# Two-layer graph network (attention layer, then degree-normalised layer) in raw Bass: five hand-synchronised engine streams, windowed edge gathers, one-hot matmul aggregation

A Trainium2 kernel in raw Bass, reviewed for correctness before it was run.

## The reference

~~~python
import numpy as np
import jax
import jax.numpy as jnp
def _softmax(x, axis=-1):
    return jax.nn.softmax(x, axis=axis)
def _gelu(x):
    return jax.nn.gelu(x, approximate=True)
def _silu(x):
    return jax.nn.silu(x)
def _sigmoid(x):
    return jax.nn.sigmoid(x)
def _layernorm(x, axis=-1, eps=1e-05):
    m = jnp.mean(x, axis=axis, keepdims=True)
    v = jnp.var(x, axis=axis, keepdims=True)
    return (x - m) / jnp.sqrt(v + eps)
def _scatter_add(tgt, idx, src, axis=0):
    return tgt.at[idx].add(src)
def _segment_sum(src, seg, n):
    return jax.ops.segment_sum(src, seg, n)
kernel_name = 'mk_gnn_preln_d2_gnn_r8_421809'
def setup_inputs(seed: int=0):
    np.random.seed(seed)
    _w = jnp.asarray
    def _rec_inputs():
        import jax
        import jax.numpy as jnp
        _gk = jax.random.key(seed)
        x = -0.0002117 + 1 * jax.random.normal(jax.random.fold_in(_gk, 1), (6250, 256), jnp.float32)
        src = jax.random.randint(jax.random.fold_in(_gk, 2), (200000,), 0, 6250, jnp.int32)
        dst = jax.random.randint(jax.random.fold_in(_gk, 3), (200000,), 0, 6250, jnp.int32)
        _o = jnp.argsort(dst, stable=True)
        src = src[_o]
        dst = dst[_o]
        return (x, src, dst)
    x, src, dst = _rec_inputs()
    def _L0_gnn_setup():
        import jax, jax.numpy as jnp
        import numpy as np
        N_NODES = 12500
        N_EDGES = 400000
        IN_F = 256
        OUT_F = 256
        NEG_SLOPE = 0.2
        key = jax.random.key(seed)
        ks = jax.random.split(key, 8)
        x = jax.random.normal(ks[0], (N_NODES, IN_F), dtype=jnp.float32)
        Wv = jax.random.normal(ks[1], (IN_F, OUT_F), dtype=jnp.float32) / np.sqrt(IN_F)
        bv = jnp.zeros((OUT_F,), dtype=jnp.float32)
        wq = jax.random.normal(ks[2], (OUT_F,), dtype=jnp.float32) / np.sqrt(OUT_F)
        bq = jnp.zeros((), dtype=jnp.float32)
        wk = jax.random.normal(ks[3], (OUT_F,), dtype=jnp.float32) / np.sqrt(OUT_F)
        bk = jnp.zeros((), dtype=jnp.float32)
        src = jax.random.randint(ks[4], (N_EDGES,), 0, N_NODES, dtype=jnp.int32)
        dst = jax.random.randint(ks[5], (N_EDGES,), 0, N_NODES, dtype=jnp.int32)
        return {'x': x, 'Wv': Wv, 'bv': bv, 'wq': wq, 'bq': bq, 'wk': wk, 'bk': bk, 'src': src, 'dst': dst}
    _L0_gnn_all = _L0_gnn_setup()
    _L0_gnn_in = {k: v for k, v in _L0_gnn_all.items() if k in ('Wv', 'bv', 'wq', 'bq', 'wk', 'bk')}
    del _L0_gnn_all
    def _L1_gnn_setup():
        import jax, jax.numpy as jnp
        import numpy as np
        N_NODES = 3125
        N_EDGES = 50000
        D = 256
        key = jax.random.key(seed)
        k1, k2, k3, k4, k5 = jax.random.split(key, 5)
        feat = jax.random.normal(k1, (N_NODES, D), dtype=jnp.float32)
        src = jax.random.randint(k2, (N_EDGES,), 0, N_NODES, dtype=jnp.int32)
        dst = jax.random.randint(k3, (N_EDGES,), 0, N_NODES, dtype=jnp.int32)
        a = float(np.sqrt(6.0 / (D + D)))
        W1 = jax.random.uniform(k4, (D, D), minval=-a, maxval=a, dtype=jnp.float32)
        W2 = jax.random.uniform(k5, (D, D), minval=-a, maxval=a, dtype=jnp.float32)
        b = jnp.zeros((D,), dtype=jnp.float32)
        return {'feat': feat, 'W1': W1, 'W2': W2, 'b': b, 'src': src, 'dst': dst}
    _L1_gnn_all = _L1_gnn_setup()
    _L1_gnn_in = {k: v for k, v in _L1_gnn_all.items() if k in ('W1', 'W2', 'b')}
    del _L1_gnn_all
    return {'x': x, 'src': src, 'dst': dst, 'L0_gnn_Wv': _L0_gnn_in['Wv'], 'L0_gnn_bv': _L0_gnn_in['bv'], 'L0_gnn_wq': _L0_gnn_in['wq'], 'L0_gnn_bq': _L0_gnn_in['bq'], 'L0_gnn_wk': _L0_gnn_in['wk'], 'L0_gnn_bk': _L0_gnn_in['bk'], 'L1_gnn_W1': _L1_gnn_in['W1'], 'L1_gnn_W2': _L1_gnn_in['W2'], 'L1_gnn_b': _L1_gnn_in['b']}
def reference(x, src, dst, L0_gnn_Wv, L0_gnn_bv, L0_gnn_wq, L0_gnn_bq, L0_gnn_wk, L0_gnn_bk, L1_gnn_W1, L1_gnn_W2, L1_gnn_b):
    import jax
    import jax.numpy as jnp
    def _L0_gnn_ref(x, Wv, bv, wq, bq, wk, bk, src, dst):
        import jax, jax.numpy as jnp
        import numpy as np
        N_NODES = 12500
        N_EDGES = 400000
        IN_F = 256
        OUT_F = 256
        NEG_SLOPE = 0.2
        n = x.shape[0]
        h = x @ Wv + bv
        q = h @ wq + bq
        k = h @ wk + bk
        e = q[src] + k[dst]
        c = jnp.where(e > 0, e, NEG_SLOPE * e)
        m = jax.ops.segment_max(c, dst, num_segments=n)
        ex = jnp.exp(c - m[dst])
        s = jax.ops.segment_sum(ex, dst, num_segments=n)
        attn = ex / s[dst]
        msg = h[src] * attn[:, None]
        out = jax.ops.segment_sum(msg, dst, num_segments=n)
        return out
    def _L1_gnn_ref(feat, W1, W2, b, src, dst):
        import jax, jax.numpy as jnp
        import numpy as np
        N_NODES = 3125
        N_EDGES = 50000
        D = 256
        n = feat.shape[0]
        ones = jnp.ones(src.shape[0], dtype=feat.dtype)
        out_deg = jnp.maximum(jax.ops.segment_sum(ones, src, num_segments=n), 1.0)
        in_cnt = jax.ops.segment_sum(ones, dst, num_segments=n)
        t1 = feat @ W1
        msg = t1[src] + feat[src] * feat[dst] @ W2
        scale = jnp.sqrt(out_deg[src]) * jnp.sqrt(out_deg[dst])
        msg = msg / scale[:, None]
        agg = jax.ops.segment_sum(msg, dst, num_segments=n)
        embed = jnp.where(in_cnt[:, None] > 0, t1 + agg, jnp.zeros_like(t1))
        embed = embed + b
        embed = jax.nn.leaky_relu(embed, negative_slope=0.01)
        norm = jnp.linalg.norm(embed, axis=1, keepdims=True)
        embed = embed / jnp.maximum(norm, 1e-12)
        return embed
    h = jnp.maximum(_layernorm(x, axis=-1), 0.0)
    x = x + _L0_gnn_ref(h, L0_gnn_Wv, L0_gnn_bv, L0_gnn_wq, L0_gnn_bq, L0_gnn_wk, L0_gnn_bk, src, dst)
    h = jnp.maximum(_layernorm(x, axis=-1), 0.0)
    x = x + _L1_gnn_ref(h, L1_gnn_W1, L1_gnn_W2, L1_gnn_b, src, dst)
    return x
_drawn_inputs = setup_inputs
def setup_inputs(seed=0):
    import zlib
    import numpy as np
    out = dict(_drawn_inputs(seed))
    spreads = {'L0_gnn_bv': (0.0, 0.1), 'L1_gnn_b': (0.0, 2.0)}
    factors = {'L0_gnn_wk': 2.81, 'L1_gnn_W2': 2.819}
    for name, (base, spread) in spreads.items():
        noise = np.random.default_rng([zlib.crc32(name.encode()), seed]).standard_normal(out[name].shape)
        drawn = base * np.exp(spread * noise) if base else spread * noise
        out[name] = jnp.asarray(drawn.astype(out[name].dtype))
    for name, factor in factors.items():
        out[name] = (out[name] * factor).astype(out[name].dtype)
    return out
~~~

## The kernel

A first version; none has passed the check yet.

The kernel runs both pre-norm graph layers in one launch. It finds where each block of 125 destination nodes starts in the sorted edge list, then streams windows of 4352 edges per block. Source rows are gathered by indirect DMA and summed per destination with one-hot or softmax-weighted matmuls, keeping a running maximum for the attention. Out-degrees come from a bf16 one-hot histogram spread over the blocks of layer 0. Layer 1 factors the message sum so that W1 and W2 are applied once per block.

~~~python
import concourse.bass as bass
from concourse import mybir
from contextlib import ExitStack
N, D, E = 6250, 256, 200000
P = 125
NB = N // P
T = 34
TC = T // 2
WIN = T * 128
RMAX = -(-E // WIN)
TW = 264
ONE, QC, RS = D, D + 1, D
EC = E // P
SPL = 160
NS = E // SPL
HT = EC // NB
BIG = 1e28
NODST = 7000.0
MAGIC = 12582912.0
def gnn(nc, x, src, dst, Wv, bv, wq, bq, wk, bk, W1, W2, b1, out):
    f32, bf16, i32, u32, u8 = mybir.dt.float32, mybir.dt.bfloat16, mybir.dt.int32, mybir.dt.uint32, mybir.dt.uint8
    ALU, ACT, AX = mybir.AluOpType, mybir.ActivationFunctionType, mybir.AxisListType
    edges = nc.dram_tensor("edges", (E + WIN, 2), i32).ap()
    splits = nc.dram_tensor("splits", (NS,), f32).ap()
    startd = nc.dram_tensor("startd", (NB + 1,), f32).ap()
    wind = nc.dram_tensor("wind", (1, RMAX * NB), i32).ap()
    tab0 = nc.dram_tensor("tab0", (N, TW), f32).ap()
    tab1 = nc.dram_tensor("tab1", (N, TW), f32).ap()
    x1d = nc.dram_tensor("x1d", (N, D), f32).ap()
    ctx = ExitStack()
    with ctx:
        def sb(name, shape, dt=f32):
            return ctx.enter_context(nc.sbuf_tensor(name, shape, dt))
        def pb(name, shape, dt=f32):
            return ctx.enter_context(nc.psum_tensor(name, shape, dt))
        def sem(name):
            return ctx.enter_context(nc.semaphore(name))
        rows = [sb(f"rows{h}", [128, T, TW]) for h in range(2)]
        wts = [sb(f"wts{h}", [128, T, P]) for h in range(2)]
        acc = sb("acc", [P, NB, D + 1])
        edge = [sb(f"edge{h}", [128, T, 2], i32) for h in range(2)]
        ndl = [sb(f"ndl{h}", [128, T]) for h in range(2)]
        oh_lo_m = sb("oh_lo_m", [P, HT * P], bf16)
        oh_lo = oh_lo_m[:].rearrange("p (t s) -> p t s", s=P)
        oh_hi = sb("oh_hi", [P, HT, NB], bf16)
        src_lo = sb("src_lo", [P, EC], u8)
        src_hi = sb("src_hi", [P, EC], u8)
        slot_i = sb("slot_i", [128, 128], i32)
        slot = sb("slot", [128, 128])
        slot_b = sb("slot_b", [128, 128], bf16)
        part_i = sb("part_i", [128, 1], i32)
        part = sb("part", [128, 1])
        ident = sb("ident", [128, 128])
        ones = sb("ones", [128, 128])
        base_i = sb("base_i", [128, NB], i32)
        base = sb("base", [128, NB])
        thr = sb("thr", [128, 1])
        first = sb("first", [128, RMAX + 1])
        later = sb("later", [128, RMAX + 1])
        rstep_i = sb("rstep_i", [1, RMAX + 1], i32)
        rstep = sb("rstep", [1, RMAX + 1])
        Wv_s = sb("Wv_s", [128, 2, D])
        W1_s = sb("W1_s", [128, 2, D])
        W2_s = sb("W2_s", [128, 2, D])
        bv_s, wq_s, wk_s, b1_s = (sb(n, [P, D]) for n in ("bv_s", "wq_s", "wk_s", "b1_s"))
        bqk = sb("bqk", [P, 2])
        mv = sb("mv", [P, NB, 2])
        rstd = sb("rstd", [P, NB])
        nmr = sb("nmr", [P, NB])
        rstd1 = sb("rstd1", [P, NB])
        nmr1 = sb("nmr1", [P, NB])
        kcol = sb("kcol", [P, NB])
        mcol = sb("mcol", [P, NB])
        outdeg = sb("outdeg", [P, NB])
        sod = sb("sod", [P, NB])
        rso = sb("rso", [P, NB])
        filled = sb("filled", [P, NB])
        stats = sb("stats", [P, NB, 6])
        hn = [sb(f"hn{h}", [P, D]) for h in range(2)]
        hT = [sb(f"hT{h}", [128, 4, P]) for h in range(2)]
        trow = [sb(f"trow{h}", [P, TW]) for h in range(2)]
        junk = sb("junk", [P, D])
        xt = [sb(f"xt{h}", [P, D]) for h in range(2)]
        x1t = [sb(f"x1t{h}", [P, D]) for h in range(2)]
        U, F = x1t, hn
        y = [sb(f"y{h}", [P, D]) for h in range(2)]
        qm = sb("qm", [128, 3, P])
        dk = sb("dk", [P, P])
        dm = sb("dm", [P, P])
        sm = sb("sm", [P, 12])
        spl_s = sb("spl_s", [P, EC // SPL])
        cnt = sb("cnt", [NB + 1, 6])
        chunk = sb("chunk", [NB + 1, SPL], i32)
        chunk_f = sb("chunk_f", [NB + 1, SPL])
        chunk_i = sb("chunk_i", [NB + 1, 1], u32)
        st_row = sb("st_row", [1, NB + 1])
        gap = sb("gap", [1, NB])
        rnd_f = sb("rnd_f", [1, RMAX + 4])
        rnd = sb("rnd", [1, 1], i32)
        padi = sb("padi", [128, T, 2], i32)
        win = wts[1][0:1, :, :].rearrange("p a b -> p (a b)")[:, 0:RMAX * NB].bitcast(i32)
        spl_b = oh_lo_m[0:NB + 1, 0:2 * NS].bitcast(f32)
        srcs = wts[0][0:P, :, :].rearrange("p a b -> p (a b)")[:, 0:EC].bitcast(i32)
        dsts = wts[0][0:P, :, :].rearrange("p a b -> p (a b)")[:, EC:2 * EC].bitcast(i32)
        pairs = wts[1][0:P, :, :].rearrange("p a b -> p (a b)")[:, 0:2 * EC].bitcast(i32) \
            .rearrange("p (e c) -> p e c", c=2)
        tmp_hi = rows[0][0:P, :, :].rearrange("p a b -> p (a b)")[:, T * TW - EC:T * TW]
        tmp_lo = rows[1][0:P, :, :].rearrange("p a b -> p (a b)")[:, T * TW - EC:T * TW]
        XH = NB // 2
        xs = [rows[h][0:P, :, :].rearrange("p a b -> p (a b)")[:, 0:XH * D]
              .rearrange("p (t d) -> p t d", d=D) for h in range(2)]
        ps_q = pb("ps_q", [128, 512])
        ps_b = pb("ps_b", [128, 2, 256])
        ps_h = pb("ps_h", [128, 512])
        ps_a = [pb(f"ps_a{h}", [128, 512]) for h in range(2)]
        ps_t = pb("ps_t", [128, 4, 128])
        ps_o = pb("ps_o", [128, 512])
        names = """edges_in consts_in x_in0 x_in1 xhalf iotas dve_iota pairs_made pairs_out pads_made split_made
            split_out split_in chunk_at chunk_in start_made start_out start_in windows_made windows_out lohi
            pre_std pre_rstd pre_scaled hn_made hn_T hT_made h_ps h_row pre_tab
            edge_in0 edge_in1 ndl_made0 ndl_made1 sq_made0 sq_made1 got00 got01 got10 got11
            used00 used01 used10 used11 half_max qT_made dk_made dm_made kb_made mb_made
            e_made0 e_made1 w_made0 w_made1 corr_in corr_made acc_made0 acc_made1
            oh_made hist_ps hist_made x_in_l0 x_in_l1 x1_made0 x1_made1 std1_in std1_made
            scaled1 f_made0 f_made1 f_out0 f_out1 x1_out0 x1_out1 deg_made sod_made rs_made rs_out
            eq_made x1_in0 x1_in1 f2_made0 f2_made1 up_made upT_made upT_copied o_ps o_read ss_made norm_made
            y_out0 y_out1 y_made0 y_made1 settled dve_c pool_c""".split()
        S = {n: sem(n) for n in names}
        def flat(t):
            return t.rearrange("p a b -> p (a b)")
        def over_tiles(col, n, w):
            return col.unsqueeze(1).to_broadcast([col.shape[0], n, w])
        def over_slots(col, n, w):
            return col.unsqueeze(2).to_broadcast([col.shape[0], n, w])
        def settle(eng):
            eng.sem_inc(S["settled"], 1)
        def rounds(eng):
            return eng.value_load(rnd[0:1, 0:1], min_val=1, max_val=RMAX)
        block = ctx.enter_context(nc.Block())
        @block.sync
        def _(sp):
            sp.dma_start(dsts, dst.rearrange("(p e) -> p e", p=P)).then_inc(S["edges_in"], 16)
            sp.dma_start(srcs, src.rearrange("(p e) -> p e", p=P)).then_inc(S["edges_in"], 16)
            xv = x.rearrange("(t p) d -> p t d", p=P)
            for h in range(2):
                sp.dma_start(xs[h], xv[:, h * XH:(h + 1) * XH, :]).then_inc(S[f"x_in{h}"], 16)
            sp.wait_ge(S["split_made"], 1)
            sp.dma_start(splits.rearrange("(p s) -> p s", p=P), spl_s[:]).then_inc(S["split_out"], 16)
            sp.wait_ge(S["split_out"], 16)
            sp.dma_start(spl_b, splits.unsqueeze(0).to_broadcast([NB + 1, NS])).then_inc(S["split_in"], 16)
            sp.wait_ge(S["pairs_made"], 1)
            sp.dma_start(edges[0:E, :].rearrange("(p e) c -> p e c", p=P), pairs).then_inc(S["pairs_out"], 16)
            sp.wait_ge(S["pads_made"], 1)
            sp.dma_start(edges[E:E + WIN, :].rearrange("(p e) c -> p e c", p=128), padi[:]).then_inc(S["pairs_out"], 16)
            sp.wait_ge(S["start_made"], 1)
            sp.dma_start(startd.unsqueeze(1), cnt[:, 4:5]).then_inc(S["start_out"], 16)
            sp.wait_ge(S["start_out"], 16)
            sp.dma_start(st_row[:], startd.unsqueeze(0)).then_inc(S["start_in"], 16)
            sp.wait_ge(S["pairs_out"], 32)
            sp.wait_ge(S["windows_made"], 1)
            sp.dma_start(wind, win).then_inc(S["windows_out"], 16)
            with sp.Fori(0, XH) as p:
                for h in range(2):
                    sp.wait_ge(S["h_row"], 2 * p + h + 1)
                    sp.dma_start(tab0[bass.ds((2 * p + h) * P, P), :], trow[h][:]).then_inc(S["pre_tab"], 16)
            sp.wait_ge(S["windows_out"], 16)
            R = rounds(sp)
            sp.wait_ge(S["pre_tab"], 16 * NB)
            with sp.Fori(0, R) as r:
                with sp.Fori(0, XH) as p:
                    k = r * XH + p
                    for h in range(2):
                        e0 = sp.value_load(wind[0:1, bass.ds(r * NB + 2 * p + h, 1)], min_val=0, max_val=E)
                        sp.wait_ge(S[f"got{h}1"], k * TC * 16)
                        sp.wait_ge(S[f"ndl_made{h}"], k)
                        sp.dma_start(edge[h][:], edges[bass.ds(e0, WIN), :].rearrange("(p e) c -> p e c", p=128)) \
                            .then_inc(S[f"edge_in{h}"], 16)
                        sp.wait_ge(S[f"x1_made{h}"], k)
                        sp.dma_start(xt[h][:], x[bass.ds((2 * p + h) * P, P), :]).then_inc(S[f"x_in_l{h}"], 16)
            KR = R * XH
            for h in range(2):
                sp.wait_ge(S[f"x1_out{h}"], KR * 16)
            sp.wait_ge(S["f_out0"], KR * 16)
            sp.wait_ge(S["f_out1"], KR * 16)
            sp.wait_ge(S["rs_made"], 1)
            with nc.allow_non_contiguous_dma(reason="one column of the table"):
                sp.dma_start(tab1.rearrange("(t p) c -> p t c", p=P)[:, :, RS:RS + 1], rso[:].unsqueeze(2)) \
                    .then_inc(S["rs_out"], 16)
            with sp.Fori(0, R) as r:
                with sp.Fori(0, XH) as p:
                    k = r * XH + p + KR
                    for h in range(2):
                        e0 = sp.value_load(wind[0:1, bass.ds(r * NB + 2 * p + h, 1)], min_val=0, max_val=E)
                        sp.wait_ge(S[f"got{h}1"], k * TC * 16)
                        sp.wait_ge(S[f"ndl_made{h}"], k)
                        sp.dma_start(edge[h][:], edges[bass.ds(e0, WIN), :].rearrange("(p e) c -> p e c", p=128)) \
                            .then_inc(S[f"edge_in{h}"], 16)
                        sp.wait_ge(S[f"y_made{h}"], r * XH + p)
                        sp.dma_start(xt[h][:], x1d[bass.ds((2 * p + h) * P, P), :]).then_inc(S[f"x1_in{h}"], 16)
            for h in range(2):
                sp.wait_ge(S[f"y_out{h}"], KR * 16)
            settle(sp)
        @block.gpsimd
        def _(pool):
            nc.gpsimd.iota(slot_i[:], [[1, 128]], base=0, channel_multiplier=0).then_inc(S["iotas"], 1)
            nc.gpsimd.iota(part_i[:], [[0, 1]], base=0, channel_multiplier=1).then_inc(S["iotas"], 1)
            nc.gpsimd.iota(base_i[:], [[P, NB]], base=0, channel_multiplier=0).then_inc(S["iotas"], 1)
            nc.gpsimd.iota(rstep_i[:], [[WIN, RMAX + 1]], base=0, channel_multiplier=0).then_inc(S["iotas"], 1)
            nc.gpsimd.memset(ones[:], 1.0).then_inc(S["iotas"], 1)
            nc.gpsimd.memset(later[:, 0:1], 0.0).then_inc(S["iotas"], 1)
            nc.gpsimd.memset(later[:, 1:RMAX + 1], 1.0).then_inc(S["iotas"], 1)
            nc.gpsimd.memset(first[:, 0:1], 1.0).then_inc(S["iotas"], 1)
            nc.gpsimd.memset(first[:, 1:RMAX + 1], 0.0).then_inc(S["iotas"], 1)
            nc.gpsimd.memset(outdeg[:], 0.0).then_inc(S["iotas"], 1)
            nc.gpsimd.memset(mcol[:], -1e30).then_inc(S["iotas"], 1)
            for h in range(2):
                nc.gpsimd.memset(trow[h][:, D:TW], 0.0).then_inc(S["pool_c"], 1)
                pool.wait_ge(S["pool_c"], h + 1)
                nc.gpsimd.memset(trow[h][:, ONE:ONE + 1], 1.0).then_inc(S["iotas"], 1)
            nc.gpsimd.memset(padi[:, :, 0:1], 0).then_inc(S["pool_c"], 1)
            nc.gpsimd.memset(padi[:, :, 1:2].bitcast(f32), NODST).then_inc(S["pool_c"], 1)
            pool.wait_ge(S["pool_c"], 4)
            pool.sem_inc(S["pads_made"], 1)
            nc.gpsimd.memset(acc[:], 0.0).then_inc(S["iotas"], 1)
            pool.wait_ge(S["edges_in"], 32)
            nc.gpsimd.tensor_scalar(tmp_hi, srcs, 0.5, 1.0 / P, ALU.add, ALU.mult).then_inc(S["pool_c"], 1)
            pool.wait_ge(S["pool_c"], 5)
            nc.gpsimd.tensor_scalar(tmp_hi, tmp_hi, -0.5, None, ALU.add).then_inc(S["pool_c"], 1)
            pool.wait_ge(S["pool_c"], 6)
            nc.gpsimd.tensor_scalar(tmp_hi, tmp_hi, MAGIC, None, ALU.add).then_inc(S["pool_c"], 1)
            pool.wait_ge(S["pool_c"], 7)
            nc.gpsimd.tensor_scalar(tmp_hi, tmp_hi, -MAGIC, None, ALU.add).then_inc(S["pool_c"], 1)
            pool.wait_ge(S["pool_c"], 8)
            nc.gpsimd.tensor_copy(src_hi[:], tmp_hi).then_inc(S["lohi"], 1)
            nc.gpsimd.tensor_scalar(tmp_lo, tmp_hi, -float(P), None, ALU.mult).then_inc(S["lohi"], 1)
            pool.wait_ge(S["chunk_at"], 1)
            nc.gpsimd.indirect_dma_start(chunk[:], None, dst.rearrange("(a b) -> a b", b=1),
                                         bass.IndirectOffsetOnAxis(chunk_i[:], 0)).then_inc(S["chunk_in"], 16)
            pool.wait_ge(S["lohi"], 3)
            pool.wait_ge(S["pre_tab"], 16 * NB)
            pool.wait_ge(S["windows_made"], 1)
            R = rounds(pool)
            for layer in range(2):
                table = (tab0, tab1)[layer]
                if layer:
                    pool.wait_ge(S["rs_out"], 16)
                with pool.Fori(0, R) as r:
                    with pool.Fori(0, XH) as p:
                        k = r * XH + p + (R * XH if layer else 0)
                        for h in range(2):
                            pool.wait_ge(S[f"edge_in{h}"], 16 * (k + 1))
                            for c in range(2):
                                pool.wait_ge(S[f"used{h}{c}"], k)
                                settle(pool)
                                for t in range(c * TC, (c + 1) * TC):
                                    nc.gpsimd.indirect_dma_start(
                                        rows[h][:, t, :], None, table,
                                        bass.IndirectOffsetOnAxis(edge[h][:, t, 0:1].bitcast(u32), 0)) \
                                        .then_inc(S[f"got{h}{c}"], 16)
        @block.vector
        def _(dve):
            V = nc.vector
            made = [0, 0]
            def own(ins):
                made[0] += 1
                ins.then_inc(S["dve_c"], 1)
                dve.wait_ge(S["dve_c"], made[1] + made[0])
            dve.wait_ge(S["edges_in"], 32)
            own(V.tensor_copy(pairs[:, :, 1:2].bitcast(f32), dsts.unsqueeze(2)))
            V.tensor_copy(spl_s[:], pairs[:, 0:EC:SPL, 1:2].bitcast(f32).rearrange("p e c -> p (e c)")).then_inc(S["split_made"], 1)
            V.tensor_copy(pairs[:, :, 0:1], srcs.unsqueeze(2)).then_inc(S["pairs_made"], 1)
            dve.wait_ge(S["iotas"], 14)
            own(V.tensor_copy(slot[:], slot_i[:]))
            own(V.tensor_copy(slot_b[:], slot_i[:]))
            own(V.tensor_copy(part[:], part_i[:]))
            own(V.tensor_copy(base[:], base_i[:]))
            own(V.tensor_copy(rstep[:], rstep_i[:]))
            V.tensor_scalar(ident[:], slot[:], part[:, 0:1], None, ALU.is_equal).then_inc(S["dve_iota"], 1)
            own(V.tensor_scalar(thr[:], part[:], float(P), None, ALU.mult))
            dve.wait_ge(S["split_in"], 16)
            own(V.tensor_scalar(spl_b, spl_b, thr[0:NB + 1, 0:1], None, ALU.is_lt))
            own(V.tensor_reduce(cnt[:, 0:1], spl_b, AX.X, ALU.add))
            own(V.tensor_scalar(cnt[:, 1:2], cnt[:, 0:1], -1.0, 0.0, ALU.add, ALU.max))
            own(V.tensor_scalar(cnt[:, 2:3], cnt[:, 1:2], float(SPL), None, ALU.mult))
            V.tensor_copy(chunk_i[:], cnt[:, 2:3]).then_inc(S["chunk_at"], 1)
            for h in range(2):
                dve.wait_ge(S[f"x_in{h}"], 16)
                for t in range(XH):
                    last = V.bn_stats(stats[:, h * XH + t, :], xs[h][:, t, :])
                own(last)
            for t in range(NB):
                last = V.bn_aggr(mv[:, t, :], stats[:, t, :])
            own(last)
            own(V.tensor_scalar(nmr[:].unsqueeze(2), mv[:, :, 1:2], 1e-5, None, ALU.add))
            V.tensor_scalar(nmr[:], nmr[:], 1.0, None, ALU.mult).then_inc(S["pre_std"], 1)
            dve.wait_ge(S["pre_rstd"], 1)
            own(V.reciprocal(rstd[:], rstd[:]))
            own(V.tensor_tensor(nmr[:].unsqueeze(2), mv[:, :, 0:1], rstd[:].unsqueeze(2), ALU.mult))
            V.tensor_scalar(nmr[:], nmr[:], -1.0, None, ALU.mult).then_inc(S["pre_scaled"], 1)
            dve.wait_ge(S["chunk_in"], 16)
            own(V.tensor_copy(chunk_f[:], chunk[:]))
            own(V.tensor_scalar(chunk_f[:], chunk_f[:], thr[0:NB + 1, 0:1], None, ALU.is_lt))
            own(V.tensor_reduce(cnt[:, 3:4], chunk_f[:], AX.X, ALU.add))
            V.tensor_tensor(cnt[:, 4:5], cnt[:, 3:4], cnt[:, 2:3], ALU.add).then_inc(S["start_made"], 1)
            dve.wait_ge(S["lohi"], 2)
            V.tensor_tensor(src_lo[:], tmp_lo, srcs, ALU.add).then_inc(S["lohi"], 1)
            dve.wait_ge(S["start_in"], 16)
            dve.wait_ge(S["pairs_out"], 32)
            own(V.tensor_tensor(win.rearrange("p (r b) -> p r b", b=NB), over_tiles(st_row[:, 0:NB], RMAX, NB),
                                over_slots(rstep[:, 0:RMAX], RMAX, NB), ALU.add))
            own(V.tensor_scalar(win, win, float(E), None, ALU.min))
            own(V.tensor_tensor(gap[:], st_row[:, 1:NB + 1], st_row[:, 0:NB], ALU.subtract))
            own(V.tensor_reduce(rnd_f[:, 0:1], gap[:], AX.X, ALU.max))
            own(V.tensor_scalar(rnd_f[:, 2:2 + RMAX], rstep[:, 0:RMAX], rnd_f[:, 0:1], None, ALU.is_lt))
            own(V.tensor_reduce(rnd_f[:, 1:2], rnd_f[:, 2:2 + RMAX], AX.X, ALU.add))
            V.tensor_scalar(rnd[:], rnd_f[:, 1:2], 1.0, None, ALU.max).then_inc(S["windows_made"], 1)
            dve.wait_ge(S["consts_in"], 9 * 16)
            made[1], start = made[0], made[0]
            made[0] = 0
            n_own = 3
            with dve.Fori(0, XH) as p:
                for h in range(2):
                    made[0] = 0
                    made[1] = start + (2 * p + h) * n_own
                    t = 2 * p + h
                    dve.wait_ge(S["h_ps"], t + 1)
                    if h == 0:
                        dve.wait_ge(S["pre_tab"], 32 * p)
                    own(V.tensor_tensor(trow[h][:, 0:D], ps_a[h][0:P, 0:D], bv_s[:], ALU.add))
                    own(V.tensor_tensor_reduce(out=junk[:], in0=trow[h][:, 0:D], in1=wq_s[:], scale=1.0, scalar=0.0,
                                               op0=ALU.mult, op1=ALU.add, accum_out=sm[:, 0:1]))
                    own(V.tensor_tensor_reduce(out=junk[:], in0=trow[h][:, 0:D], in1=wk_s[:], scale=1.0, scalar=0.0,
                                               op0=ALU.mult, op1=ALU.add, accum_out=sm[:, 1:2]))
                    V.tensor_scalar(kcol[:, bass.ds(t, 1)], sm[:, 1:2], bqk[:, 1:2], None, ALU.add)
                    V.tensor_scalar(trow[h][:, QC:QC + 1], sm[:, 0:1], bqk[:, 0:1], None, ALU.add).then_inc(S["h_row"], 1)
                    assert made[0] == n_own
            dve.wait_ge(S["lohi"], 3)
            R = rounds(dve)
            start += NB * n_own
            n_own = 19
            with dve.Fori(0, R) as r:
                with dve.Fori(0, XH) as p:
                    k = r * XH + p
                    for h in range(2):
                        i, b = 2 * k + h, 2 * p + h
                        col = bass.ds(b, 1)
                        made[0], made[1] = 0, start + i * n_own
                        w = wts[h]
                        dve.wait_ge(S[f"edge_in{h}"], 16 * (k + 1))
                        V.tensor_scalar(ndl[h][:].unsqueeze(2), edge[h][:, :, 1:2].bitcast(f32), -1.0, base[:, col],
                                        ALU.mult, ALU.add).then_inc(S[f"ndl_made{h}"], 1)
                        V.tensor_scalar(dk[:], ident[0:P, 0:P], kcol[:, col], None, ALU.mult).then_inc(S["dk_made"], 1)
                        for c in range(2):
                            part_ = w[:, c * TC:(c + 1) * TC, :]
                            if c == 0:
                                dve.wait_ge(S[f"sq_made{h}"], k + 1)
                            dve.wait_ge(S[f"got{h}{c}"], TC * 16 * (k + 1))
                            own(V.scalar_tensor_tensor(
                                out=part_, in0=part_, scalar=-BIG,
                                in1=rows[h][:, c * TC:(c + 1) * TC, QC:QC + 1].to_broadcast([128, TC, P]),
                                op0=ALU.mult, op1=ALU.add))
                            own(V.tensor_reduce(qm[:, c, :], part_.rearrange("p t s -> p s t"), AX.X, ALU.max))
                        V.tensor_tensor(qm[:, 2, :], qm[:, 0, :], qm[:, 1, :], ALU.max).then_inc(S["half_max"], 1)
                        dve.wait_ge(S["qT_made"], i + 1)
                        own(V.tensor_reduce(sm[:, 2:3], ps_q[0:P, 0:128], AX.X, ALU.max))
                        own(V.tensor_tensor(sm[:, 3:4], sm[:, 2:3], kcol[:, col], ALU.add))
                        own(V.scalar_tensor_tensor(out=sm[:, 4:5], in0=sm[:, 3:4], scalar=0.2, in1=sm[:, 3:4],
                                                   op0=ALU.mult, op1=ALU.max))
                        own(V.tensor_tensor(sm[:, 5:6], sm[:, 4:5], mcol[:, col], ALU.max))
                        V.tensor_scalar(dm[:], ident[0:P, 0:P], sm[:, 5:6], None, ALU.mult).then_inc(S["dm_made"], 1)
                        V.tensor_tensor(sm[:, 6:7], mcol[:, col], sm[:, 5:6], ALU.subtract).then_inc(S["corr_in"], 1)
                        own(V.tensor_copy(mcol[:, col], sm[:, 5:6]))
                        dve.wait_ge(S["kb_made"], i + 1)
                        for c in range(2):
                            part_ = w[:, c * TC:(c + 1) * TC, :]
                            own(V.tensor_tensor(part_, part_, over_tiles(ps_b[:, 0, 0:P], TC, P), ALU.add))
                            own(V.scalar_tensor_tensor(out=part_, in0=part_, scalar=0.2, in1=part_,
                                                       op0=ALU.mult, op1=ALU.max))
                            if c == 0:
                                dve.wait_ge(S["mb_made"], i + 1)
                            V.tensor_tensor(part_, part_, over_tiles(ps_b[:, 1, 0:P], TC, P),
                                            ALU.subtract).then_inc(S[f"e_made{c}"], 1)
                        dve.wait_ge(S["hist_ps"], i)
                        cols = bass.ds(b * HT, HT)
                        V.tensor_tensor(oh_lo, over_tiles(slot_b[0:P, 0:P], HT, P),
                                        over_slots(src_lo[:, cols], HT, P), ALU.is_equal).then_inc(S["oh_made"], 1)
                        V.tensor_tensor(oh_hi[:], over_tiles(slot_b[0:P, 0:NB], HT, NB),
                                        over_slots(src_hi[:, cols], HT, NB), ALU.is_equal).then_inc(S["oh_made"], 1)
                        dve.wait_ge(S["corr_made"], i + 1)
                        dve.wait_ge(S[f"used{h}1"], k + 1)
                        own(V.scalar_tensor_tensor(out=acc[:, col, :].rearrange("p a d -> p (a d)"),
                                                   in0=acc[:, col, :].rearrange("p a d -> p (a d)"),
                                                   scalar=sm[:, 7:8], in1=ps_a[h][0:P, 0:D + 1],
                                                   op0=ALU.mult, op1=ALU.add))
                        own(V.tensor_scalar(sm[:, 8:9], acc[:, col, D:D + 1].rearrange("p a d -> p (a d)"), 1e-30, None, ALU.max))
                        own(V.reciprocal(sm[:, 8:9], sm[:, 8:9]))
                        dve.wait_ge(S[f"x_in_l{h}"], 16 * (k + 1))
                        dve.wait_ge(S[f"x1_out{h}"], 16 * k)
                        dve.wait_ge(S[f"f_made{h}"], k)
                        made[0] += 1
                        V.scalar_tensor_tensor(out=x1t[h][:], in0=acc[:, col, 0:D].rearrange("p a d -> p (a d)"),
                                               scalar=sm[:, 8:9], in1=xt[h][:],
                                               op0=ALU.mult, op1=ALU.add).then_inc(S["dve_c"], 1)
                        dve.wait_ge(S["dve_c"], made[1] + made[0])
                        dve.sem_inc(S[f"x1_made{h}"], 1)
                        made[0] += 1
                        V.bn_stats(stats[:, 0, :], x1t[h][:]).then_inc(S["dve_c"], 1)
                        dve.wait_ge(S["dve_c"], made[1] + made[0])
                        settle(dve)
                        own(V.bn_aggr(mv[:, 0, :], stats[:, 0, :]))
                        V.tensor_scalar(sm[:, 9:10], mv[:, 0, 1:2], 1e-5, None, ALU.add).then_inc(S["std1_in"], 1)
                        dve.wait_ge(S["std1_made"], i + 1)
                        V.reciprocal(rstd1[:, col], sm[:, 10:11]).then_inc(S["scaled1"], 1)
                        dve.wait_ge(S["scaled1"], 2 * i + 1)
                        V.scalar_tensor_tensor(out=nmr1[:, col], in0=mv[:, 0, 0:1], scalar=-1.0, in1=rstd1[:, col],
                                               op0=ALU.mult, op1=ALU.mult).then_inc(S["scaled1"], 1)
                        dve.wait_ge(S["hist_ps"], i + 1)
                        V.scalar_tensor_tensor(out=outdeg[:], in0=ps_h[0:P, 0:NB], scalar=first[0:P, bass.ds(r, 1)],
                                               in1=outdeg[:], op0=ALU.mult, op1=ALU.add).then_inc(S["hist_made"], 1)
                        assert made[0] == n_own, made[0]
            steps0 = R * NB
            dve.wait_ge(S["hist_made"], steps0)
            start0 = start + steps0 * n_own
            made[0], made[1] = 0, start0
            V.tensor_scalar(outdeg[:], outdeg[:], 1.0, None, ALU.max).then_inc(S["deg_made"], 1)
            own(V.tensor_scalar(filled[:].unsqueeze(2), acc[:, :, D:D + 1], 0.0, None, ALU.is_gt))
            dve.wait_ge(S["sod_made"], 1)
            V.reciprocal(rso[:], sod[:]).then_inc(S["rs_made"], 1)
            dve.wait_ge(S["rs_made"], 1)
            n_pre = made[0]
            n_own = 8
            with dve.Fori(0, R) as r:
                with dve.Fori(0, XH) as p:
                    j = r * XH + p
                    k = j + R * XH
                    for h in range(2):
                        i, b = 2 * j + h, 2 * p + h
                        col = bass.ds(b, 1)
                        made[0], made[1] = 0, start0 + n_pre + i * n_own
                        w = wts[h]
                        dve.wait_ge(S[f"edge_in{h}"], 16 * (k + 1))
                        made[0] += 1
                        V.tensor_scalar(ndl[h][:].unsqueeze(2), edge[h][:, :, 1:2].bitcast(f32), base[:, col], None,
                                        ALU.subtract).then_inc(S["dve_c"], 1)
                        dve.wait_ge(S["dve_c"], made[1] + made[0])
                        dve.sem_inc(S[f"ndl_made{h}"], 1)
                        dve.wait_ge(S[f"used{h}1"], k)
                        own(V.tensor_tensor(w[:], over_tiles(slot[:, 0:P], T, P), over_slots(ndl[h][:], T, P), ALU.is_equal))
                        for c in range(2):
                            part_ = w[:, c * TC:(c + 1) * TC, :]
                            dve.wait_ge(S[f"got{h}{c}"], TC * 16 * (k + 1))
                            V.tensor_tensor(part_, part_,
                                            rows[h][:, c * TC:(c + 1) * TC, RS:RS + 1].to_broadcast([128, TC, P]),
                                            ALU.mult).then_inc(S[f"w_made{c}"], 1)
                        dve.wait_ge(S[f"used{h}1"], k + 1)
                        av = acc[:, col, 0:D].rearrange("p a d -> p (a d)")
                        own(V.scalar_tensor_tensor(out=av, in0=av, scalar=later[0:P, bass.ds(r, 1)],
                                                   in1=ps_a[h][0:P, 0:D], op0=ALU.mult, op1=ALU.add))
                        dve.wait_ge(S[f"f2_made{h}"], j + 1)
                        V.scalar_tensor_tensor(out=U[h][:], in0=av, scalar=rso[:, col], in1=F[h][:],
                                               op0=ALU.mult, op1=ALU.add).then_inc(S["up_made"], 1)
                        V.scalar_tensor_tensor(out=F[h][:], in0=av, scalar=rso[:, col], in1=F[h][:],
                                               op0=ALU.mult, op1=ALU.mult).then_inc(S["up_made"], 1)
                        dve.wait_ge(S["o_ps"], i + 1)
                        dve.wait_ge(S[f"y_out{h}"], 16 * j)
                        own(V.scalar_tensor_tensor(out=y[h][:], in0=ps_o[0:P, 0:D], scalar=filled[:, col], in1=b1_s[:],
                                                   op0=ALU.mult, op1=ALU.add))
                        dve.sem_inc(S["o_read"], 1)
                        own(V.scalar_tensor_tensor(out=y[h][:], in0=y[h][:], scalar=0.01, in1=y[h][:],
                                                   op0=ALU.mult, op1=ALU.max))
                        V.tensor_tensor_reduce(out=junk[:], in0=y[h][:], in1=y[h][:], scale=1.0, scalar=0.0,
                                               op0=ALU.mult, op1=ALU.add, accum_out=sm[:, 0:1]).then_inc(S["ss_made"], 1)
                        dve.wait_ge(S["norm_made"], i + 1)
                        own(V.tensor_scalar(sm[:, 1:2], sm[:, 2:3], 1e-12, None, ALU.max))
                        own(V.reciprocal(sm[:, 3:4], sm[:, 1:2]))
                        dve.wait_ge(S[f"x1_in{h}"], 16 * (j + 1))
                        own(V.scalar_tensor_tensor(out=y[h][:], in0=y[h][:], scalar=sm[:, 3:4], in1=xt[h][:],
                                                   op0=ALU.mult, op1=ALU.add))
                        dve.sem_inc(S[f"y_made{h}"], 1)
                        assert made[0] == n_own, made[0]
        @block.scalar
        def _(act):
            A = nc.scalar
            for w_s, w_d in ((Wv_s, Wv), (W1_s, W1), (W2_s, W2)):
                act.dma_start(w_s[:], w_d.rearrange("(c p) n -> p c n", p=128)).then_inc(S["consts_in"], 16)
            for r_s, r_d in ((bv_s, bv), (wq_s, wq), (wk_s, wk), (b1_s, b1)):
                act.dma_start(r_s[:], r_d.unsqueeze(0).to_broadcast([P, D])).then_inc(S["consts_in"], 16)
            for c, s_d in enumerate((bq, bk)):
                act.dma_start(bqk[:, c:c + 1], s_d.unsqueeze(0).to_broadcast([P, 1])).then_inc(S["consts_in"], 16)
            act.wait_ge(S["pre_std"], 1)
            A.activation(rstd[:], nmr[:], ACT.Sqrt).then_inc(S["pre_rstd"], 1)
            act.wait_ge(S["pre_scaled"], 1)
            for t in range(NB):
                h = t % 2
                if t >= 2:
                    act.wait_ge(S["hn_T"], t - 1)
                A.activation(hn[h][:], xs[t // XH][:, t % XH, :], ACT.Relu, bias=nmr[:, t:t + 1],
                             scale=rstd[:, t:t + 1]).then_inc(S["hn_made"], 1)
                act.wait_ge(S["hn_T"], t + 1)
                A.activation(hT[h][:, 0:2, :], ps_t[:, 2 * h:2 * h + 2, 0:P], ACT.Copy).then_inc(S["hT_made"], 1)
            act.wait_ge(S["windows_out"], 16)
            R = rounds(act)
            with act.Fori(0, R) as r:
                with act.Fori(0, XH) as p:
                    k = r * XH + p
                    for h in range(2):
                        i, b = 2 * k + h, 2 * p + h
                        col = bass.ds(b, 1)
                        act.wait_ge(S[f"ndl_made{h}"], k + 1)
                        act.wait_ge(S[f"used{h}1"], k)
                        for t in range(T):
                            last = A.activation(wts[h][:, t, :], slot[:, 0:P], ACT.Square, bias=ndl[h][:, t:t + 1])
                        last.then_inc(S[f"sq_made{h}"], 1)
                        act.wait_ge(S["corr_in"], i + 1)
                        A.activation(sm[:, 7:8], sm[:, 6:7], ACT.Exp).then_inc(S["corr_made"], 1)
                        for c in range(2):
                            act.wait_ge(S[f"e_made{c}"], i + 1)
                            part_ = wts[h][:, c * TC:(c + 1) * TC, :]
                            A.activation(part_, part_, ACT.Exp).then_inc(S[f"w_made{c}"], 1)
                        act.wait_ge(S["std1_in"], i + 1)
                        A.activation(sm[:, 10:11], sm[:, 9:10], ACT.Sqrt).then_inc(S["std1_made"], 1)
                        act.wait_ge(S["scaled1"], 2 * i + 2)
                        act.wait_ge(S[f"f_out{h}"], 16 * k)
                        A.activation(trow[h][:, 0:D], x1t[h][:], ACT.Relu, bias=nmr1[:, col],
                                     scale=rstd1[:, col]).then_inc(S[f"f_made{h}"], 1)
                        rows_of = bass.ds(b * P, P)
                        act.dma_start(x1d[rows_of, :], x1t[h][:]).then_inc(S[f"x1_out{h}"], 16)
                        act.wait_ge(S[f"f_made{h}"], k + 1)
                        act.dma_start(tab1[rows_of, :], trow[h][:]).then_inc(S[f"f_out{h}"], 16)
            act.wait_ge(S["deg_made"], 1)
            A.activation(sod[:], outdeg[:], ACT.Sqrt).then_inc(S["sod_made"], 1)
            with act.Fori(0, R) as r:
                with act.Fori(0, XH) as p:
                    j = r * XH + p
                    for h in range(2):
                        i, b = 2 * j + h, 2 * p + h
                        col = bass.ds(b, 1)
                        act.wait_ge(S[f"x1_in{h}"], 16 * (j + 1))
                        act.wait_ge(S["upT_made"], i)
                        A.activation(F[h][:], xt[h][:], ACT.Relu, bias=nmr1[:, col],
                                     scale=rstd1[:, col]).then_inc(S[f"f2_made{h}"], 1)
                        act.wait_ge(S["upT_made"], i + 1)
                        A.activation(hT[h][:], ps_t[:, :, 0:P], ACT.Copy).then_inc(S["upT_copied"], 1)
                        act.wait_ge(S["ss_made"], i + 1)
                        A.activation(sm[:, 2:3], sm[:, 0:1], ACT.Sqrt).then_inc(S["norm_made"], 1)
                        act.wait_ge(S[f"y_made{h}"], j + 1)
                        act.dma_start(out[bass.ds(b * P, P), :], y[h][:]).then_inc(S[f"y_out{h}"], 16)
        @block.tensor
        def _(pe):
            TE = nc.tensor
            pe.wait_ge(S["dve_iota"], 1)
            pe.wait_ge(S["consts_in"], 9 * 16)
            with pe.Fori(0, XH) as p:
                for h in range(2):
                    t = 2 * p + h
                    pe.wait_ge(S["hn_made"], t + 1)
                    if h == 0:
                        pe.wait_ge(S["hT_made"], 2 * p)
                    for c in range(2):
                        last = TE.transpose(ps_t[:, 2 * h + c, 0:P], hn[h][:, c * 128:(c + 1) * 128], ident[0:P, 0:P])
                    last.then_inc(S["hn_T"], 1)
                    pe.wait_ge(S["hT_made"], t + 1)
                    if h == 0:
                        pe.wait_ge(S["h_row"], 2 * p)
                    for c in range(2):
                        last = TE.matmul(ps_a[h][0:P, 0:D], hT[h][:, c, :], Wv_s[:, c, :], start=(c == 0), stop=(c == 1))
                    last.then_inc(S["h_ps"], 1)
            pe.wait_ge(S["windows_made"], 1)
            pe.wait_ge(S["h_row"], NB)
            R = rounds(pe)
            def sums(h, k, i, width):
                for c in range(2):
                    pe.wait_ge(S[f"w_made{c}"], i + 1)
                    for t in range(c * TC, (c + 1) * TC):
                        last = TE.matmul(ps_a[h][0:P, 0:width], wts[h][:, t, :], rows[h][:, t, 0:width],
                                         start=(t == 0), stop=(t == T - 1))
                    last.then_inc(S[f"used{h}{c}"], 1)
            with pe.Fori(0, R) as r:
                with pe.Fori(0, XH) as p:
                    k = r * XH + p
                    for h in range(2):
                        i = 2 * k + h
                        pe.wait_ge(S["dk_made"], i + 1)
                        pe.wait_ge(S["e_made1"], i)
                        TE.matmul(ps_b[:, 0, 0:P], ones[0:P, :], dk[:], start=True, stop=True).then_inc(S["kb_made"], 1)
                        pe.wait_ge(S["half_max"], i + 1)
                        TE.transpose(ps_q[0:P, 0:128], qm[:, 2, :], ident[:]).then_inc(S["qT_made"], 1)
                        pe.wait_ge(S["dm_made"], i + 1)
                        TE.matmul(ps_b[:, 1, 0:P], ones[0:P, :], dm[:], start=True, stop=True).then_inc(S["mb_made"], 1)
                        sums(h, k, i, D + 1)
                        pe.wait_ge(S["oh_made"], 2 * i + 2)
                        pe.wait_ge(S["hist_made"], i)
                        for t in range(HT):
                            last = TE.matmul(ps_h[0:P, 0:NB], oh_lo[:, t, :], oh_hi[:, t, :], start=(t == 0), stop=(t == HT - 1))
                        last.then_inc(S["hist_ps"], 1)
            with pe.Fori(0, R) as r:
                with pe.Fori(0, XH) as p:
                    j = r * XH + p
                    k = j + R * XH
                    for h in range(2):
                        i = 2 * j + h
                        sums(h, k, 2 * k + h, D)
                        pe.wait_ge(S["up_made"], 2 * i + 2)
                        pe.wait_ge(S["upT_copied"], i)
                        for c in range(4):
                            m = (U, F)[c // 2][h]
                            last = TE.transpose(ps_t[:, c, 0:P], m[:, c % 2 * 128:(c % 2 + 1) * 128], ident[0:P, 0:P])
                        last.then_inc(S["upT_made"], 1)
                        pe.wait_ge(S["upT_copied"], i + 1)
                        pe.wait_ge(S["o_read"], i)
                        for c in range(4):
                            last = TE.matmul(ps_o[0:P, 0:D], hT[h][:, c, :], (W1_s, W2_s)[c // 2][:, c % 2, :],
                                             start=(c == 0), stop=(c == 3))
                        last.then_inc(S["o_ps"], 1)
_INS = ["x", "src", "dst", "L0_gnn_Wv", "L0_gnn_bv", "L0_gnn_wq", "L0_gnn_bq", "L0_gnn_wk", "L0_gnn_bk",
        "L1_gnn_W1", "L1_gnn_W2", "L1_gnn_b"]
def kernel(**inputs):
    import numpy as _np
    import concourse.bacc as _bacc
    from concourse import mybir as _mybir
    from concourse.bass_utils import run_bass_kernel_spmd as _run
    nc = _bacc.Bacc("TRN2", target_bir_lowering=False, num_devices=1)
    arrays, args = {}, []
    for name in _INS:
        a = _np.ascontiguousarray(inputs[name])
        if a.ndim == 0:
            a = a.reshape(1)
        arrays[f"in_{name}"] = a
        args.append(nc.dram_tensor(f"in_{name}", a.shape, _mybir.dt.from_np(a.dtype), kind="ExternalInput").ap())
    args.append(nc.dram_tensor("out_0", (N, D), _mybir.dt.float32, kind="ExternalOutput").ap())
    gnn(nc, *args)
    r = _run(nc, [arrays], core_ids=[0])
    return r.results[0]["out_0"]
~~~

## The check

The check is the build for the chip, then a run in the instruction-level simulator with its race detector on. The run must end, and the outputs must be finite and agree with the reference within bounds. The ways it can end:

A. it passes
B. a data race: two accesses to the same memory (SBUF, PSUM or DRAM) that nothing orders, a PSUM bank conflict among them
C. a semaphore race: a wait that different increments can meet, or an increment or clear that is not ordered with a wait and can change what the wait sees
D. deadlock or hang: instructions wait on each other for ever, whether the build finds the cycle, the simulator stops, or the run times out
E. NaN or inf turns up in an output or on the way
F. wrong values: finite, but they differ from the reference by more than the check allows
G. a read of memory that was never written or still holds another tile's data, or an access out of bounds
H. the build refuses the kernel: no space, an operand or instruction that the hardware rules do not allow, or a check of the builder such as low-precision accumulation
I. the chip stops the program with an error

## The review, before the run

**Space.** With each SBUF tensor rounded up to 32 bytes, the total is about 210.7 KB per partition, against about 213 KB usable. It is tight but fits. PSUM takes seven banks. `ps_b` is `[128, 2, 256]` fp32, so both of its halves lie in one 2 KiB bank.

**Trips.** A block holds about 4000 edges with a spread near 63, so `R` should be 1 and `k` stays below 50. `got` peaks near 13600.

**Own-engine counts.** Layer 0 has 4 + 4 + 1 + 4 + 3 + 3 = 19 steps on `dve_c`, layer 1 has 8, and the pre-loop has 3. All match `n_own`. `iotas` reaches exactly 14, and `pool_c` steps 1 to 8 match their waits.

**Semaphores shared by DMAs.** `pre_tab`, `got`, `x1_out`, `f_out` and `y_out` are each waited at the full total issued so far. The next DMA is held back until that wait has passed. `w_made` is raised by ACT in layer 0 and by DVE in layer 1, and `used` orders the two phases. No semaphore race was found.

**Aliases.**
- `win` overlays `pairs`; DVE waits `pairs_out` 32 first, and ACT waits `windows_out` before its squares.
- `srcs` and `dsts` in `wts[0]` are released through `lohi` 3 and then `ndl_made`.
- `xs` and the `tmp` areas in `rows` are released by `pre_tab` 16*NB and `lohi` 3 before the gathers.
- `U` and `F` reuse `x1t` and `hn` only after `x1_out`, `rs_out` and `upT_made`.

**Deadlock.** The order kb, transpose, mb, sums, histogram on PE was followed against DVE and ACT. DVE raises `oh_made` before it waits on `used`, and PE needs only `hist_made` from the previous step. No cycle was found.

**PSUM, bank by bank.** `ps_t`, `ps_q`, `ps_h`, `ps_o` and both `ps_a` banks alternate cleanly. `ps_b` does not.
- PE fills half 0 (kb), then after `pe.wait_ge(S["dm_made"], i + 1)` writes half 1: `TE.matmul(ps_b[:, 1, 0:P], ones[0:P, :], dm[:], ...)`.
- DVE raises `dm_made`, does two one-column operations, and waits `kb_made`, which was met long before.
- DVE then reads half 0 in `own(V.tensor_tensor(part_, part_, over_tiles(ps_b[:, 0, 0:P], TC, P), ALU.add))`.
- `dve.wait_ge(S["mb_made"], i + 1)` comes only after that add and the leaky step.

So in every block the mb write and the first kb read have no order between them. The read covers 17 * 125 = 2125 elements, over 2 µs at one per cycle, and starts soon after `dm_made` releases the matmul. The Trainium skill's PSUM page says that two engines in the same bank and quadrant collide even at disjoint columns. The guard `pe.wait_ge(S["e_made1"], i)` protects the bank only for the kb write. A spare eighth bank, or `mb_made` waited before the first add, would close it.

**Edge buffer.** SP reloads `edge[h]` after `got{h}1` and `ndl_made{h}`, but never waits for `got{h}0`. The first 17 gathers also take their indices from `edge[h]`. This is safe if Pool reads the indices at issue. The skill's DMA page says that completion is not FIFO per issuing engine. This is a second, weaker suspicion of the same kind.

**Same-engine write-after-read.** `mcol` is read and then copied over, and `F` is read by the `U` operation and then overwritten. Both rely on in-order DVE and should be accepted.

**Uninitialised reads.** All 264 columns of `trow` are set, pad edges use source 0 and destination 7000, and `wts` is fully written before use. The final search chunk starts at 199840 and ends at 200000, in bounds.

**Numerics.** Square times -1e28 stays below 1e36, so nothing overflows. A node without in-edges would get weight 1 on nearest misses, but at mean degree 32 there is none. The histogram values are exact in bf16. The layer 1 factoring `U@W1 + F@W2` matches the reference.

**Build.** Mild doubts remain: `value_load` from DRAM, the `[51,160]` gather from a `[200000,1]` view, register-offset scalar operands, and the narrow SBUF margin.

The least trusted place is the shared `ps_b` bank.

A 22%, B 51%, C 4%, D 4%, E 2%, F 4%, G 3%, H 9%, I 1%

Forecast: B

## The result

The version failed with a data race.

~~~text
RaceCondition: Single-core race (core 0)
WRITE(mcol) without proper synchronization with prior op READ(mcol) which is DVE instruction #495, but this WRITE is only synchronized with DVE instructions through #493.
Prior Instruction I-1154 : DVE TensorTensor out=[dt.float32@sm_set+6:[[12, 125], [1, 1]]] in=[dt.float32@mcol_set:R[DVE_tmp_1148][[50, 125], [1, 1]], dt.float32@sm_set+5:[[12, 125], [1, 1]]] op=AluOpType.subtract  update:S[corr_in]++1
Current Instruction I-1155 : DVE TensorCopy out=[dt.float32@mcol_set:R[DVE_tmp_1148][[50, 125], [1, 1]]] in=[dt.float32@sm_set+5:[[12, 125], [1, 1]]]  update:S[dve_c]++1
~~~

## The repair

A later version passed the same check. Against the failing version:

~~~diff
--- before.py
+++ after.py
@@ -110,11 +110,13 @@
         xs = [rows[h][0:P, :, :].rearrange("p a b -> p (a b)")[:, 0:XH * D]
               .rearrange("p (t d) -> p t d", d=D) for h in range(2)]
         ps_q = pb("ps_q", [128, 512])
-        ps_b = pb("ps_b", [128, 2, 256])
+        ps_k = pb("ps_k", [128, 512])
+        ps_m = pb("ps_m", [128, 512])
         ps_h = pb("ps_h", [128, 512])
         ps_a = [pb(f"ps_a{h}", [128, 512]) for h in range(2)]
         ps_t = pb("ps_t", [128, 4, 128])
         ps_o = pb("ps_o", [128, 512])
+        ps_tt = [ps_t[:], ps_o[:].rearrange("p (c n) -> p c n", n=128)]
         names = """edges_in consts_in x_in0 x_in1 xhalf iotas dve_iota pairs_made pairs_out pads_made split_made
             split_out split_in chunk_at chunk_in start_made start_out start_in windows_made windows_out lohi
             pre_std pre_rstd pre_scaled hn_made hn_T hT_made h_ps h_row pre_tab
@@ -369,16 +371,17 @@
                         own(V.tensor_tensor(sm[:, 5:6], sm[:, 4:5], mcol[:, col], ALU.max))
                         V.tensor_scalar(dm[:], ident[0:P, 0:P], sm[:, 5:6], None, ALU.mult).then_inc(S["dm_made"], 1)
                         V.tensor_tensor(sm[:, 6:7], mcol[:, col], sm[:, 5:6], ALU.subtract).then_inc(S["corr_in"], 1)
-                        own(V.tensor_copy(mcol[:, col], sm[:, 5:6]))
+                        dve.wait_ge(S["corr_in"], i + 1)
+                        own(V.tensor_tensor(mcol[:, col], sm[:, 5:6], sm[:, 5:6], ALU.max))
                         dve.wait_ge(S["kb_made"], i + 1)
                         for c in range(2):
                             part_ = w[:, c * TC:(c + 1) * TC, :]
-                            own(V.tensor_tensor(part_, part_, over_tiles(ps_b[:, 0, 0:P], TC, P), ALU.add))
+                            own(V.tensor_tensor(part_, part_, over_tiles(ps_k[:, 0:P], TC, P), ALU.add))
                             own(V.scalar_tensor_tensor(out=part_, in0=part_, scalar=0.2, in1=part_,
                                                        op0=ALU.mult, op1=ALU.max))
                             if c == 0:
                                 dve.wait_ge(S["mb_made"], i + 1)
-                            V.tensor_tensor(part_, part_, over_tiles(ps_b[:, 1, 0:P], TC, P),
+                            V.tensor_tensor(part_, part_, over_tiles(ps_m[:, 0:P], TC, P),
                                             ALU.subtract).then_inc(S[f"e_made{c}"], 1)
                         dve.wait_ge(S["hist_ps"], i)
                         cols = bass.ds(b * HT, HT)
@@ -497,7 +500,7 @@
                 A.activation(hn[h][:], xs[t // XH][:, t % XH, :], ACT.Relu, bias=nmr[:, t:t + 1],
                              scale=rstd[:, t:t + 1]).then_inc(S["hn_made"], 1)
                 act.wait_ge(S["hn_T"], t + 1)
-                A.activation(hT[h][:, 0:2, :], ps_t[:, 2 * h:2 * h + 2, 0:P], ACT.Copy).then_inc(S["hT_made"], 1)
+                A.activation(hT[h][:, 0:2, :], ps_tt[h][:, 0:2, 0:P], ACT.Copy).then_inc(S["hT_made"], 1)
             act.wait_ge(S["windows_out"], 16)
             R = rounds(act)
             with act.Fori(0, R) as r:
@@ -557,7 +560,7 @@
                     if h == 0:
                         pe.wait_ge(S["hT_made"], 2 * p)
                     for c in range(2):
-                        last = TE.transpose(ps_t[:, 2 * h + c, 0:P], hn[h][:, c * 128:(c + 1) * 128], ident[0:P, 0:P])
+                        last = TE.transpose(ps_tt[h][:, c, 0:P], hn[h][:, c * 128:(c + 1) * 128], ident[0:P, 0:P])
                     last.then_inc(S["hn_T"], 1)
                     pe.wait_ge(S["hT_made"], t + 1)
                     if h == 0:
@@ -582,11 +585,11 @@
                         i = 2 * k + h
                         pe.wait_ge(S["dk_made"], i + 1)
                         pe.wait_ge(S["e_made1"], i)
-                        TE.matmul(ps_b[:, 0, 0:P], ones[0:P, :], dk[:], start=True, stop=True).then_inc(S["kb_made"], 1)
+                        TE.matmul(ps_k[:, 0:P], ones[0:P, :], dk[:], start=True, stop=True).then_inc(S["kb_made"], 1)
                         pe.wait_ge(S["half_max"], i + 1)
                         TE.transpose(ps_q[0:P, 0:128], qm[:, 2, :], ident[:]).then_inc(S["qT_made"], 1)
                         pe.wait_ge(S["dm_made"], i + 1)
-                        TE.matmul(ps_b[:, 1, 0:P], ones[0:P, :], dm[:], start=True, stop=True).then_inc(S["mb_made"], 1)
+                        TE.matmul(ps_m[:, 0:P], ones[0:P, :], dm[:], start=True, stop=True).then_inc(S["mb_made"], 1)
                         sums(h, k, i, D + 1)
                         pe.wait_ge(S["oh_made"], 2 * i + 2)
                         pe.wait_ge(S["hist_made"], i)
~~~

## Which parts matter

Each of these was run through the same check:

- only the part of the repair at lines 118 to 372 (from `names = """edges_in consts_in x_in0 x_in1 xhalf iotas dve_iota pairs_m`) of the failing version: failed with a data race ("PsumBankConflict: PSUM bank conflict (core 0): DVE READ(ps_b) and the earlier PE WRITE(ps_b) both use PSUM bank 1, partitions 0-31, and nothing orders them: the earlier instruction is PE instruction #203 and engine DVE is only synchronized with PE instructions through #202. Two engines may not access one 2048-byte PSUM bank within the same 32-partition quadrant at the same time, reads included and whether or not their bytes overlap (here partitions 0-127 on PE and 0-127 on DVE): the bank is one single-ported RAM per partition and the hardware does not ar")
- the repair without its part at lines 560 to 560 (from `last = TE.transpose(ps_t[:, 2 * h + c, 0:P], hn[h][:, c * 128:(c + 1) `) of the failing version: read memory that it had not written, or went out of bounds ("RuntimeError: Attempt to read data for psum tensor ps_o (id: 8) accessed memory that's uninitialized")

## Why

**The first fault** is a write after a read on one engine, with no wait between the two. In each layer 0 block DVE issues these lines:

- `own(V.tensor_tensor(sm[:, 5:6], sm[:, 4:5], mcol[:, col], ALU.max))`, which increments `dve_c` and then waits on it;
- `V.tensor_scalar(dm[:], ...)`, which increments only `dm_made`;
- `V.tensor_tensor(sm[:, 6:7], mcol[:, col], sm[:, 5:6], ALU.subtract).then_inc(S["corr_in"], 1)`, which reads `mcol`;
- `own(V.tensor_copy(mcol[:, col], sm[:, 5:6]))`, which writes the same column.

`own` waits after its instruction, not before it. The last DVE wait before the copy therefore covers the max and nothing later. Only ACT waits on `corr_in`. The message says the same: the read is #495, and the write is ordered only through #493.

The numbers point to the first block. One instruction per call gives 132 before the DVE pre-loop, 250 in it, and 13 more to the subtract, 395 in all. The pre-loop has 100 `tensor_tensor_reduce` calls with an accumulator output. Counting each as two, an inference that fits, gives exactly 495.

**What cures it.** `dve.wait_ge(S["corr_in"], i + 1)` before the write waits for the read's own increment. DVE raises `corr_in` once per block, so `i + 1` can be met only by this block's subtract. This is real ordering, not a silenced check. With this change in, the run that had only the part at lines 118 to 372 no longer reported `mcol`.

The same line pair also replaces `tensor_copy` by a max of `sm[:, 5:6]` with itself, which gives the same value. Whether that swap is needed was not run.

**A second fault stood behind the first.** That partial run then stopped on a bank conflict in `ps_b`. PE issues 50 * 4 = 200 instructions in its pre-loop. The first block's kb matmul, `qm` transpose and mb matmul are then #201, #202 and #203. DVE had waited `qT_made`, so it was ordered through #202. It read half 0 of `ps_b` before waiting `mb_made`, so nothing ordered that read against #203, which writes half 1 of the same bank.

The split into `ps_k` and ps_m puts the two in different banks and so removes the conflict. Each is written only after DVE's reads of the previous block, through `pe.wait_ge(S["e_made1"], i)`. The split brings PSUM to eight banks, all of them. Waiting `mb_made` before the first add would be smaller (not run).

**The `ps_tt` change is a separate matter.** Without its line 560, PE still fills `ps_t` while ACT reads `ps_o` for odd blocks, hence the uninitialised read. That shows only that the transpose and copy lines must change together.

Nothing shows that the pair was needed. PE waits `hT_made` for each block before its next transpose. The partial run kept the old `ps_t` lines and got past the PE pre-loop without a report on it. The repair without the whole pair was not run.

**Not settled.** Layer 1 has a similar pair: the `U` operation reads `F[h]` and the next one overwrites it, with no wait between them. The diff leaves both lines alone and the repaired version passed. Nothing shown says why the checker refuses one pair and accepts the other.

## On a chip

For `mcol`, no harm on a chip is shown: the Trainium skill's page "VectorE: DVE Perf Modes" says an instruction that is not held may start before earlier ones finish, but its measured stale data are reads after writes, not this order. If the write did land first, the correction would become exp(0) = 1, which in a first window only multiplies an `acc` of zeros, so by the code it would show only in a block with a second window. The `ps_b` conflict behind it would do harm whenever the two accesses overlap in time: the skill's "PSUM — Partial Sum Buffer" page measures a collision error with status 1004 and wrong read data for such pairs.

## The review in hindsight

The letter was right, but the place named was not the first to fail. The review had the failing pair in hand and closed it: "`mcol` is read and then copied over, and `F` is read by the `U` operation and then overwritten. Both rely on in-order DVE and should be accepted." It assumed that issue order on one engine counts as ordering, and no line of the kernel was given for that.

The code spoke against it. Most dependent pairs of DVE operations go through `own`, which waits on `dve_c`. The subtract carries only `corr_in`, and no DVE line waits on `corr_in`. Listing the last wait before the copy would have shown that it covers the max and not the subtract.

For `F` the acceptance held: those lines are unchanged in the version that passed. The `edge[h]` suspicion also came to nothing in the check, since the SP waits are unchanged too.

The `ps_b` finding was correct in mechanism and detail. The partial run reported exactly that conflict once `mcol` was ordered, and the repair used the spare eighth bank that the review proposed. It came second because the copy into `mcol` precedes the first `ps_b` read in DVE order.

## What to carry to other kernels

In hand-synchronised code, check write-after-read pairs on a single engine as well as reads after writes: find the last wait before the write and ask whether it covers the reader. A semaphore that only another engine waits on does not by itself order the engine that raises it. When two matmul outputs share a PSUM bank, check every read of one against the write of the other, since disjoint columns do not help. After the first race is cured, run the check again, since another may stand behind it.
